# Moving the residual additions of the final layer-norm tail, for all but the first group, from the Vector engine to GpSimd

A Trainium2 kernel in raw Bass, reviewed for correctness before it was run.

## The reference

~~~python
import numpy as np
import jax
import jax.numpy as jnp
def _softmax(x, axis=-1):
    return jax.nn.softmax(x, axis=axis)
def _gelu(x):
    return jax.nn.gelu(x, approximate=True)
def _silu(x):
    return jax.nn.silu(x)
def _sigmoid(x):
    return jax.nn.sigmoid(x)
def _layernorm(x, axis=-1, eps=1e-05):
    m = jnp.mean(x, axis=axis, keepdims=True)
    v = jnp.var(x, axis=axis, keepdims=True)
    return (x - m) / jnp.sqrt(v + eps)
def _scatter_add(tgt, idx, src, axis=0):
    return tgt.at[idx].add(src)
def _segment_sum(src, seg, n):
    return jax.ops.segment_sum(src, seg, n)
kernel_name = 'mk_xattn_seq_d1_seqx_r8_fe7c05'
def setup_inputs(seed: int=0):
    np.random.seed(seed)
    _w = jnp.asarray
    def _rec_inputs():
        import jax
        import jax.numpy as jnp
        _rk = jax.random.key(seed)
        x = -0.0002928 + 1 * jax.random.normal(jax.random.fold_in(_rk, 1), (16, 128, 128), jnp.float32)
        _lenS = 128 - jax.random.randint(jax.random.fold_in(_rk, 7), (16,), 0, max(1, 128 // 4) + 1, jnp.int32)
        _lenS2 = 77 - jax.random.randint(jax.random.fold_in(_rk, 8), (16,), 0, max(1, 77 // 4) + 1, jnp.int32)
        _ctx_1024P = jax.random.normal(jax.random.fold_in(_rk, 11), (16, 16, 128), jnp.float32)
        _ctx_1024c = jax.random.dirichlet(jax.random.fold_in(_rk, 511), 0.3 * jnp.ones((16,), jnp.float32), (16, 77))
        _ctx_1024t = jnp.einsum('bsk,bkd->bsd', _ctx_1024c, _ctx_1024P)
        _ctx_1024t = _ctx_1024t * jax.lax.rsqrt(jnp.mean(jnp.square(_ctx_1024t)) + 1e-12) * 0.953939
        ctx_1024 = -1.39393e-06 + 0.999914 * (_ctx_1024t + 0.3 * jax.random.normal(jax.random.fold_in(_rk, 611), (16, 77, 128), jnp.float32))
        return (x, ctx_1024)
    x, ctx_1024 = _rec_inputs()
    def _L0_xattn_setup():
        import jax, jax.numpy as jnp
        import numpy as np
        B, S, SE, D, H, FF, E, K = (2, 256, 256, 128, 16, 512, 8, 2)
        HD = D // H
        def _layernorm(x, g, b):
            m = x.mean(-1, keepdims=True)
            v = ((x - m) ** 2).mean(-1, keepdims=True)
            return (x - m) / jnp.sqrt(v + 1e-05) * g + b
        def _attn(q_in, k_in, v_in, wq, bq, wk, bk, wv, bv, wo, bo, causal):
            Bq, Sq, Dm = q_in.shape
            Sk = k_in.shape[1]
            Q = (q_in @ wq + bq).reshape(Bq, Sq, H, HD)
            Kp = (k_in @ wk + bk).reshape(Bq, Sk, H, HD)
            V = (v_in @ wv + bv).reshape(Bq, Sk, H, HD)
            scores = jnp.einsum('bqhd,bkhd->bhqk', Q, Kp) / jnp.sqrt(jnp.float32(HD))
            if causal:
                mask = jnp.tril(jnp.ones((Sq, Sk), bool))
                scores = jnp.where(mask, scores, -jnp.inf)
            a = jax.nn.softmax(scores, axis=-1)
            o = jnp.einsum('bhqk,bkhd->bqhd', a, V).reshape(Bq, Sq, Dm)
            return o @ wo + bo
        def _moe(x, rw, rb, w1, b1, w2, b2):
            T = x.shape[0] * x.shape[1]
            xf = x.reshape(T, D)
            router_weights = jax.nn.softmax(xf @ rw + rb, axis=-1)
            topw, topi = jax.lax.top_k(router_weights, K)
            topw = jax.nn.softmax(topw, axis=-1)
            combine = jnp.zeros((T, E), xf.dtype).at[jnp.arange(T)[:, None], topi].add(topw)
            h = jax.nn.gelu(jnp.einsum('td,edf->etf', xf, w1) + b1[:, None, :], approximate=False)
            eo = jnp.einsum('etf,efd->etd', h, w2) + b2[:, None, :]
            out = jnp.einsum('etd,te->td', eo, combine)
            return out.reshape(x.shape)
        key = jax.random.key(seed)
        ks = jax.random.split(key, 32)
        w = lambda k, shape: jax.random.normal(k, shape, jnp.float32) * 0.02
        inp = {'x': jax.random.normal(ks[0], (B, S, D), jnp.float32), 'encoder_output': jax.random.normal(ks[1], (B, SE, D), jnp.float32), 'sa_wq': w(ks[2], (D, D)), 'sa_bq': jnp.zeros((D,), jnp.float32), 'sa_wk': w(ks[3], (D, D)), 'sa_bk': jnp.zeros((D,), jnp.float32), 'sa_wv': w(ks[4], (D, D)), 'sa_bv': jnp.zeros((D,), jnp.float32), 'sa_wo': w(ks[5], (D, D)), 'sa_bo': jnp.zeros((D,), jnp.float32), 'ca_wq': w(ks[6], (D, D)), 'ca_bq': jnp.zeros((D,), jnp.float32), 'ca_wk': w(ks[7], (D, D)), 'ca_bk': jnp.zeros((D,), jnp.float32), 'ca_wv': w(ks[8], (D, D)), 'ca_bv': jnp.zeros((D,), jnp.float32), 'ca_wo': w(ks[9], (D, D)), 'ca_bo': jnp.zeros((D,), jnp.float32), 'ln1_g': jnp.ones((D,), jnp.float32), 'ln1_b': jnp.zeros((D,), jnp.float32), 'ln2_g': jnp.ones((D,), jnp.float32), 'ln2_b': jnp.zeros((D,), jnp.float32), 'ln3_g': jnp.ones((D,), jnp.float32), 'ln3_b': jnp.zeros((D,), jnp.float32), 'router_w': w(ks[10], (D, E)), 'router_b': jnp.zeros((E,), jnp.float32), 'e_w1': w(ks[11], (E, D, FF)), 'e_b1': jnp.zeros((E, FF), jnp.float32), 'e_w2': w(ks[12], (E, FF, D)), 'e_b2': jnp.zeros((E, D), jnp.float32)}
        return inp
    _L0_xattn_all = _L0_xattn_setup()
    _L0_xattn_in = {k: v for k, v in _L0_xattn_all.items() if k in ('sa_wq', 'sa_bq', 'sa_wk', 'sa_bk', 'sa_wv', 'sa_bv', 'sa_wo', 'sa_bo', 'ca_wq', 'ca_bq', 'ca_wk', 'ca_bk', 'ca_wv', 'ca_bv', 'ca_wo', 'ca_bo', 'ln1_g', 'ln1_b', 'ln2_g', 'ln2_b', 'ln3_g', 'ln3_b', 'router_w', 'router_b', 'e_w1', 'e_b1', 'e_w2', 'e_b2')}
    del _L0_xattn_all
    return {'x': x, 'ctx_1024': ctx_1024, 'L0_xattn_sa_wq': _L0_xattn_in['sa_wq'], 'L0_xattn_sa_bq': _L0_xattn_in['sa_bq'], 'L0_xattn_sa_wk': _L0_xattn_in['sa_wk'], 'L0_xattn_sa_bk': _L0_xattn_in['sa_bk'], 'L0_xattn_sa_wv': _L0_xattn_in['sa_wv'], 'L0_xattn_sa_bv': _L0_xattn_in['sa_bv'], 'L0_xattn_sa_wo': _L0_xattn_in['sa_wo'], 'L0_xattn_sa_bo': _L0_xattn_in['sa_bo'], 'L0_xattn_ca_wq': _L0_xattn_in['ca_wq'], 'L0_xattn_ca_bq': _L0_xattn_in['ca_bq'], 'L0_xattn_ca_wk': _L0_xattn_in['ca_wk'], 'L0_xattn_ca_bk': _L0_xattn_in['ca_bk'], 'L0_xattn_ca_wv': _L0_xattn_in['ca_wv'], 'L0_xattn_ca_bv': _L0_xattn_in['ca_bv'], 'L0_xattn_ca_wo': _L0_xattn_in['ca_wo'], 'L0_xattn_ca_bo': _L0_xattn_in['ca_bo'], 'L0_xattn_ln1_g': _L0_xattn_in['ln1_g'], 'L0_xattn_ln1_b': _L0_xattn_in['ln1_b'], 'L0_xattn_ln2_g': _L0_xattn_in['ln2_g'], 'L0_xattn_ln2_b': _L0_xattn_in['ln2_b'], 'L0_xattn_ln3_g': _L0_xattn_in['ln3_g'], 'L0_xattn_ln3_b': _L0_xattn_in['ln3_b'], 'L0_xattn_router_w': _L0_xattn_in['router_w'], 'L0_xattn_router_b': _L0_xattn_in['router_b'], 'L0_xattn_e_w1': _L0_xattn_in['e_w1'], 'L0_xattn_e_b1': _L0_xattn_in['e_b1'], 'L0_xattn_e_w2': _L0_xattn_in['e_w2'], 'L0_xattn_e_b2': _L0_xattn_in['e_b2']}
def reference(x, ctx_1024, L0_xattn_sa_wq, L0_xattn_sa_bq, L0_xattn_sa_wk, L0_xattn_sa_bk, L0_xattn_sa_wv, L0_xattn_sa_bv, L0_xattn_sa_wo, L0_xattn_sa_bo, L0_xattn_ca_wq, L0_xattn_ca_bq, L0_xattn_ca_wk, L0_xattn_ca_bk, L0_xattn_ca_wv, L0_xattn_ca_bv, L0_xattn_ca_wo, L0_xattn_ca_bo, L0_xattn_ln1_g, L0_xattn_ln1_b, L0_xattn_ln2_g, L0_xattn_ln2_b, L0_xattn_ln3_g, L0_xattn_ln3_b, L0_xattn_router_w, L0_xattn_router_b, L0_xattn_e_w1, L0_xattn_e_b1, L0_xattn_e_w2, L0_xattn_e_b2):
    import jax
    import jax.numpy as jnp
    def _L0_xattn_ref(x, encoder_output, sa_wq, sa_bq, sa_wk, sa_bk, sa_wv, sa_bv, sa_wo, sa_bo, ca_wq, ca_bq, ca_wk, ca_bk, ca_wv, ca_bv, ca_wo, ca_bo, ln1_g, ln1_b, ln2_g, ln2_b, ln3_g, ln3_b, router_w, router_b, e_w1, e_b1, e_w2, e_b2):
        import jax, jax.numpy as jnp
        import numpy as np
        B, S, SE, D, H, FF, E, K = (2, 256, 256, 128, 16, 512, 8, 2)
        HD = D // H
        def _layernorm(x, g, b):
            m = x.mean(-1, keepdims=True)
            v = ((x - m) ** 2).mean(-1, keepdims=True)
            return (x - m) / jnp.sqrt(v + 1e-05) * g + b
        def _attn(q_in, k_in, v_in, wq, bq, wk, bk, wv, bv, wo, bo, causal):
            Bq, Sq, Dm = q_in.shape
            Sk = k_in.shape[1]
            Q = (q_in @ wq + bq).reshape(Bq, Sq, H, HD)
            Kp = (k_in @ wk + bk).reshape(Bq, Sk, H, HD)
            V = (v_in @ wv + bv).reshape(Bq, Sk, H, HD)
            scores = jnp.einsum('bqhd,bkhd->bhqk', Q, Kp) / jnp.sqrt(jnp.float32(HD))
            if causal:
                mask = jnp.tril(jnp.ones((Sq, Sk), bool))
                scores = jnp.where(mask, scores, -jnp.inf)
            a = jax.nn.softmax(scores, axis=-1)
            o = jnp.einsum('bhqk,bkhd->bqhd', a, V).reshape(Bq, Sq, Dm)
            return o @ wo + bo
        def _moe(x, rw, rb, w1, b1, w2, b2):
            T = x.shape[0] * x.shape[1]
            xf = x.reshape(T, D)
            router_weights = jax.nn.softmax(xf @ rw + rb, axis=-1)
            topw, topi = jax.lax.top_k(router_weights, K)
            topw = jax.nn.softmax(topw, axis=-1)
            combine = jnp.zeros((T, E), xf.dtype).at[jnp.arange(T)[:, None], topi].add(topw)
            h = jax.nn.gelu(jnp.einsum('td,edf->etf', xf, w1) + b1[:, None, :], approximate=False)
            eo = jnp.einsum('etf,efd->etd', h, w2) + b2[:, None, :]
            out = jnp.einsum('etd,te->td', eo, combine)
            return out.reshape(x.shape)
        x = _layernorm(x + _attn(x, x, x, sa_wq, sa_bq, sa_wk, sa_bk, sa_wv, sa_bv, sa_wo, sa_bo, True), ln1_g, ln1_b)
        x = _layernorm(x + _attn(x, encoder_output, encoder_output, ca_wq, ca_bq, ca_wk, ca_bk, ca_wv, ca_bv, ca_wo, ca_bo, False), ln2_g, ln2_b)
        x = _layernorm(x + _moe(x, router_w, router_b, e_w1, e_b1, e_w2, e_b2), ln3_g, ln3_b)
        return x
    x = _L0_xattn_ref(x, ctx_1024, L0_xattn_sa_wq, L0_xattn_sa_bq, L0_xattn_sa_wk, L0_xattn_sa_bk, L0_xattn_sa_wv, L0_xattn_sa_bv, L0_xattn_sa_wo, L0_xattn_sa_bo, L0_xattn_ca_wq, L0_xattn_ca_bq, L0_xattn_ca_wk, L0_xattn_ca_bk, L0_xattn_ca_wv, L0_xattn_ca_bv, L0_xattn_ca_wo, L0_xattn_ca_bo, L0_xattn_ln1_g, L0_xattn_ln1_b, L0_xattn_ln2_g, L0_xattn_ln2_b, L0_xattn_ln3_g, L0_xattn_ln3_b, L0_xattn_router_w, L0_xattn_router_b, L0_xattn_e_w1, L0_xattn_e_b1, L0_xattn_e_w2, L0_xattn_e_b2)
    return x
_drawn_inputs = setup_inputs
def setup_inputs(seed=0):
    import zlib
    import numpy as np
    out = dict(_drawn_inputs(seed))
    spreads = {'L0_xattn_sa_bq': (0.0, 0.8),
     'L0_xattn_sa_bk': (0.0, 2.0),
     'L0_xattn_sa_bv': (0.0, 0.272),
     'L0_xattn_sa_bo': (0.0, 0.1),
     'L0_xattn_ca_bq': (0.0, 2.0),
     'L0_xattn_ca_bk': (0.0, 2.0),
     'L0_xattn_ca_bv': (0.0, 0.31),
     'L0_xattn_ca_bo': (0.0, 0.1),
     'L0_xattn_ln1_g': (1.0, 0.2),
     'L0_xattn_ln1_b': (0.0, 0.1),
     'L0_xattn_ln2_g': (1.0, 0.2),
     'L0_xattn_ln2_b': (0.0, 0.1),
     'L0_xattn_ln3_g': (1.0, 0.2),
     'L0_xattn_ln3_b': (0.0, 0.1),
     'L0_xattn_router_b': (0.0, 0.1),
     'L0_xattn_e_b1': (0.0, 0.516),
     'L0_xattn_e_b2': (0.0, 0.1)}
    factors = {'L0_xattn_sa_wq': 8.0,
     'L0_xattn_sa_wk': 8.0,
     'L0_xattn_sa_wv': 4.454,
     'L0_xattn_ca_wq': 8.0,
     'L0_xattn_ca_wk': 8.0}
    for name, (base, spread) in spreads.items():
        noise = np.random.default_rng([zlib.crc32(name.encode()), seed]).standard_normal(out[name].shape)
        drawn = base * np.exp(spread * noise) if base else spread * noise
        out[name] = jnp.asarray(drawn.astype(out[name].dtype))
    for name, factor in factors.items():
        out[name] = (out[name] * factor).astype(out[name].dtype)
    return out
~~~

## The kernel before

This version passed the check below.

Parts that the change does not touch are left out, as marked.

~~~python
from contextlib import ExitStack
import numpy as np
import concourse.bass as bass
from concourse import mybir
F32, F32R, BF16, I32 = mybir.dt.float32, mybir.dt.float32r, mybir.dt.bfloat16, mybir.dt.int32
ALU, ACT, AX = mybir.AluOpType, mybir.ActivationFunctionType, mybir.AxisListType
P = 128
HEADS, HD = 16, 8
GROUPS, J = 4, 4
EPS = 1e-5
EXPERTS, TOPK = 8, 2
CONSTS = 3 * P + GROUPS
ROWS_AHEAD = 8
ROW = P + 2
class Attention:
    def __init__(self, name, keys, w):
        self.name, self.keys, self.w = name, keys, w
        self.kpad = keys + keys % 2
        self.causal = name == "sa"
class Router:
    pass
class SlotTable:
# ... lines 23 to 34 left out
def expert_constants(tokens, slots):
    e, e9, m, s = np.arange(EXPERTS), np.arange(EXPERTS + 1), np.arange(tokens // P), np.arange(slots)
    parts = [EXPERTS - e, e * tokens, m * P, (e[None, :] < e9[:, None]).ravel(), s, e9, e9 * tokens, s * P]
    return np.tile(np.concatenate(parts).astype(np.float32)[None, :], (P, 1))
# ... lines 39 to 48 left out
def build(nc, x, ctx_1024, sa, ca, moe, out, consts, expert_consts, rows_of_results):
    B, S, D = x.shape
    T_ALL = B * S
    F = moe["w1"].shape[2]
    FC = F // P
    SLOTS = slot_count(T_ALL)
    SC = ctx_1024.shape[1]
    PAIRS = B // 2
    KNOWN = PAIRS - 2
    EARLY = full_tiles_at_least(KNOWN * 2 * P)
    LATE = SLOTS - EARLY
    SCALE = float(HD) ** -0.5
    stack = ExitStack()
    with stack:
        def sb(name, shape, dt=F32):
            return stack.enter_context(nc.sbuf_tensor(name, shape, dt))
        def sem(name):
            return stack.enter_context(nc.semaphore(name))
        bank = [stack.enter_context(nc.psum_tensor(f"bank{n}", [P, 512], F32)) for n in range(8)]
        ACT_BANK, DVE_BANK = 6, 7
# ... lines 69 to 77 left out
        falling, region, tile_starts, below, slot_no, expert_no, region9, slot_rows = (
            ecst[:, int(a):int(b)] for a, b in zip(cut[:-1], cut[1:]))
        residual = sb("residual", [P, B, D])
        rw = sb("router_w", [D, EXPERTS])
        late_rows = sb("late_rows", [P, EXPERTS + EXPERTS * D + 2 * D])
# ... lines 83 to 85 left out
        dispatched = nc.dram_tensor("dispatched", [(EXPERTS + 1) * T_ALL, ROW], F32).ap()
        results = nc.dram_tensor("results", [TOPK * T_ALL, D], F32).ap()
# ... lines 88 to 110 left out
        def kind(name, keys, w):
# ... lines 112 to 126 left out
            if k.causal:
                with nc.sbuf_tensor(f"{name}_qm", [P, J, GROUPS, 2 * P], F32R) as k.qm, nc.sbuf_tensor(f"{name}_km", [P, J, GROUPS * 2 * keys + 2], F32R) as k.km:
# ... lines 129 to 186 left out
        SA = kind("sa", S, sa)
        CA = kind("ca", SC, ca)
        KINDS = (SA, CA)
        MOE = Slots()
# ... lines 191 to 193 left out
        ROUTER_OPS = 32
        SELECTED = 19
        tb = SlotTable()
        EARLY_OPS, KEPT_OPS, LATE_OPS = 13, 4, 14
# ... lines 198 to 206 left out
        AHEAD = ROWS_AHEAD
        RING = EARLY
# ... lines 209 to 219 left out
        TN = 4
        TAIL = B // TN
        yy = [SA.pt_all[:, c * B * D:(c + 1) * B * D].rearrange("p (b d) -> p b d", b=B) for c in range(2)]
        y3, o3 = yy
        bs3, off3, ba3, ve3, rs3 = sb("bs3", [P, B, 9]), sb("off3", [P, B]), sb("ba3", [P, B, 2]), sb("ve3", [P, B]), sb("rs3", [P, B])
        s_yy = [sem(f"yy{q}") for q in range(TAIL)]
        s_off3, s_y3a, s_y3, s_bs3, s_ba3, s_rs3, s_xn3, s_g3, s_o3 = (sem("t_" + n) for n in "off3 y3a y3 bs3 ba3 rs3 xn3 g3 o3".split())
        s_out, s_spread0, s_pool_ones = sem("s_out"), sem("s_spread0"), sem("pool_ones")
        s_spread, s_cast = sem("spread_ready"), sem("constants_cast")
        SETUP = 12
# ... lines 230 to 232 left out
        ORDER = [
# ... lines 234 to 265 left out
        FINAL = [
# ... lines 267 to 325 left out
        FIRST_ITERATION = -max(o[3] for o in ORDER)
# ... lines 327 to 343 left out
        def _(sp):
# ... lines 345 to 350 left out
            for k in KINDS:
# ... lines 352 to 354 left out
                sp.dma_start(k.rows[:, :], k.w["rows"].rearrange("(o d) -> o d", o=1).to_broadcast([P, 4 * D])).then_inc(k.s_rows, 16)
            sp.dma_start(residual[:, :, :], x.rearrange("b p d -> p b d")).then_inc(s_residual, 16)
            def turn(k, p, u):
                if k.causal and after_pair(p):
# ... lines 359 to 371 left out
            def spread_keys(k, p, u):
# ... lines 373 to 379 left out
                for j in range(J):
                    whole = slice(32 * j, 32 * j + 32)
                    sp.dma_start(k.km[whole, j, 0:GROUPS * 2 * k.keys].bitcast(F32), k.ku[whole, :, :].rearrange("r g n -> r (g n)").bitcast(F32)).then_inc(k.s_bdk, 16)
            def spread_terms(k, p, u):
# ... lines 384 to 390 left out
                for j in range(J):
                    rows = slice(32 * j + 8, 32 * j + 32)
                    sp.dma_start(k.qm[rows, j].rearrange("r g n -> r (g n)").bitcast(F32), k.qu[rows, :, :].rearrange("r g n -> r (g n)").bitcast(F32)).then_inc(k.s_bdq, 16)
            sp.dma_start(rw[:, :], moe["rw"]).then_inc(s_late, 16)
# ... lines 395 to 399 left out
            SPARE = -(-(SLOTS * P - TOPK * T_ALL) // (2 * P)) * 2 * P
# ... lines 401 to 427 left out
            for n in range(SLOTS - AHEAD, SLOTS):
                scattered(sp, n)
            for q in range(TAIL):
                for c in range(TOPK):
                    src = results[c * T_ALL:(c + 1) * T_ALL, :].rearrange("(p b) d -> p b d", p=P)
                    sp.dma_start(yy[c][:, TN * q:TN * q + TN, :], src[:, TN * q:TN * q + TN, :]).then_inc(s_yy[q], 16)
            for q in range(TAIL):
                sp.wait_ge(s_o3, TN * (q + 1))
                sp.dma_start(out[TN * q:TN * q + TN].rearrange("b p d -> p b d"), o3[:, TN * q:TN * q + TN, :]).then_inc(s_out, 16)
            sp.wait_ge(s_out, 16 * TAIL)
        @block.tensor
        def _(pe):
# ... lines 440 to 635 left out
        def _(act):
# ... lines 637 to 678 left out
            def shift(k, p, u):
# ... lines 680 to 684 left out
                for j in range(J):
                    rows = slice(32 * j, 32 * j + 8)
                    src = bank[home_of(p)[k, "shift", u][0]][rows, 0:P].rearrange("r (o n) -> r o n", o=1).to_broadcast([8, GROUPS, P])
                    act.copy(k.qm[rows, j, :, P * u:P * u + P], src).then_inc(k.s_sha, 1)
# ... lines 689 to 741 left out
            slots((lambda n: slot_hidden(MOE, n, 0), 0))
            for q in range(TAIL):
                act.wait_ge(s_off3, q + 1)
                act.wait_ge(s_rs3, q + 1)
                act.wait_ge(s_y3, q + 1)
                for b in range(TN * q, TN * q + TN):
                    act.activation(y3[:, b, :], y3[:, b, :], ACT.Identity, bias=off3[:, b:b + 1], scale=rs3[:, b:b + 1]).then_inc(s_xn3, 1)
        @block.vector
        def _(dve):
# ... lines 751 to 769 left out
            def rest(b, bias, h, l, w):
                return dve.scalar_tensor_tensor(out=l[:, 0:w], in0=bank[b][:, 0:w], scalar=bias[:, :], in1=h[:, 0:w].bitcast(F32),
                                                op0=ALU.add, op1=ALU.subtract)
            def project(k, p, u):
                dve.wait_ge(k.s_hq, p + 1)
# ... lines 775 to 777 left out
            def project_keys(k, p, u):
                dve.wait_ge(k.s_hk, p + 1)
                if after_pair(p):
                    dve.wait_ge(k.s_rk_ps, p * 2)
                rest(home_of(p)[k, "project_keys", u][0], k.bk, k.hk, k.lk, 2 * k.keys).then_inc(k.s_lk, 1)
            def spread_keys(k, p, u):
                dve.wait_ge(k.s_rk_ps, p * 2 + u + 1)
                if after_pair(p):
                    dve.wait_ge(k.s_s2_ps, p * 8)
                    dve.wait_ge(k.s_bdk, p * 64)
                n = 2 * k.keys
                dve.tensor_tensor(k.ku[:, 2 * u:2 * u + 2, :], bank[home_of(p)[k, "spread_keys", u][0]][:, :].rearrange("r (g n) -> r g n", g=2)[:, :, 0:n],
                                  kones[:, 2 * u:2 * u + 2].rearrange("r (g o) -> r g o", o=1).to_broadcast([P, 2, n]), ALU.add).then_inc(k.s_ku, 1)
            def values(k, p, u):
                dve.wait_ge(k.s_v_ps, p + 1)
                if not after_pair(p):
                    dve.wait_ge(k.s_rows, 16)
                if after_pair(p):
                    dve.wait_ge(k.s_u_ps, p * 4)
                for_all = k.bv[0:k.keys, :].rearrange("n (o g c) -> n o g c", o=1, g=GROUPS).to_broadcast([k.keys, 2, GROUPS, 32])
                dve.tensor_tensor(k.vo[:, :, :, 0:32], bank[home_of(p)[k, "values", u][0]][0:k.keys, 0:2 * P].rearrange("n (b g c) -> n b g c", b=2, g=GROUPS),
                                  for_all, ALU.add).then_inc(k.s_vo, 1)
            def scores(k, p, part):
                u, half = divmod(part, 2)
                if after_pair(p) and half == 0:
                    dve.wait_ge(k.s_mm, (p - 1) * 2 + u + 1)
                for g in (2 * half, 2 * half + 1):
                    dve.wait_ge(k.s_s1_ps, p * 8 + 4 * u + g + 1)
                    dve.tensor_reduce(k.nm[:, u, g, :], bank[home_of(p)[k, "scores", u][g % 2]][:, :].rearrange("q (j n) -> q j n", j=J)[:, :, 0:k.keys],
                                      AX.X, ALU.max, negate=True).then_inc(k.s_nm, 1)
            def shift(k, p, u):
                if after_pair(p):
                    dve.wait_ge(k.s_mt_ps, (p - 1) * 2 + u + 1)
                dve.wait_ge(k.s_nm, p * 8 + 4 * u + 4)
                nm = k.nm[:, u].rearrange("q g j -> q j g")
                dve.tensor_copy(k.mm[:, u, :, 0:4], nm).then_inc(k.s_mmh, 1)
                dve.wait_ge(k.s_mmh, p * 2 + u + 1)
                dve.tensor_tensor(k.mm[:, u, :, 4:8], nm, k.mm[:, u, :, 0:4].bitcast(F32), ALU.subtract).then_inc(k.s_mm, 1)
            def restore(k, p, part):
                u, half = divmod(part, 2)
                if after_pair(p) and half == 0:
                    dve.wait_ge(k.s_on, (p - 1) * 4 + 2 * u + 2)
                    dve.wait_ge(k.s_ot_ps, (p - 1) * 2 + u + 1)
                h = half
                dve.wait_ge(k.s_t_ps, p * 4 + 2 * u + h + 1)
                t = bank[home_of(p)[k, "mix", u][h]][:, :]
                sums = t.rearrange("q (j s r) -> q s j r", j=J, s=2)[:, :, :, 32]
                dve.reciprocal(k.rd[:, u, h], sums).then_inc(k.s_rd, 1)
                dve.wait_ge(k.s_rd, p * 4 + 2 * u + h + 1)
                vals = bass.AP(t.tensor, t.offset, [list(t.ap[0]), [64, 2], [P + HD, J], [1, HD]])
                dve.tensor_tensor(k.on[:, u, 64 * h:64 * h + 64].rearrange("q (s j d) -> q s j d", s=2, j=J), vals,
                                  k.rd[:, u, h].rearrange("q s (j o) -> q s j o", o=1).to_broadcast([P, 2, J, HD]), ALU.mult).then_inc(k.s_on, 1)
            def norm(k, p, u):
                n = p * 2 + u + 1
                dve.wait_ge(k.s_w_ps, n)
                if not k.causal:
                    dve.wait_ge(SA.s_xr, n)
                elif not after_pair(p):
                    dve.wait_ge(s_pool_setup, 4)
                if after_pair(p):
                    dve.wait_ge(k.s_xn, n - 2)
                dve.tensor_tensor(k.y[:, u, :], bank[home_of(p)[k, "norm", u][0]][:, 0:D], residual[:, bass.ds(p * 2 + u, 1), :].rearrange("q o d -> q (o d)"), ALU.add).then_inc(k.s_y, 1)
                dve.wait_ge(k.s_y, n)
                dve.bn_stats(k.bs[:, u, 0:6], k.y[:, u, :]).then_inc(k.s_bs, 1)
                dve.wait_ge(k.s_bs, n)
                if after_pair(p):
                    dve.wait_ge(k.s_rs, n - 2)
                dve.bn_aggr(k.ba[:, u, :], k.bs[:, u, :]).then_inc(k.s_ba, 1)
                dve.wait_ge(k.s_ba, n)
                dve.scalar_tensor_tensor(out=k.xn[:, u, :], in0=k.y[:, u, :], scalar=k.ba[:, u, 0:1], in1=k.g, op0=ALU.subtract, op1=ALU.mult).then_inc(k.s_xn, 1)
                dve.wait_ge(k.s_xn, n)
                dve.wait_ge(k.s_rs, n)
                if after_pair(p):
                    dve.wait_ge(CA.s_xt_ps, p) if k.causal else dve.wait_ge(r.s_xt_ps, p)
                    if not k.causal:
                        dve.wait_ge(r.s_xe1, p)
                    dve.wait_ge(k.s_xr, n - 2)
                dve.scalar_tensor_tensor(out=k.x1[:, u, :], in0=k.xn[:, u, :], scalar=k.rs[:, u:u + 1], in1=k.b, op0=ALU.mult, op1=ALU.add).then_inc(k.s_x1, 1)
            done = [0]
            def routed(p, ins):
                done[0] = done[0] % ROUTER_OPS + 1
                ins.then_inc(r.s_rt, 1)
                dve.wait_ge(r.s_rt, p * ROUTER_OPS + done[0])
            def wide(t):
                return t[:, :].rearrange("q (v o) -> q v o", o=1).to_broadcast([P, 2, EXPERTS])
            def each(t):
                return t.rearrange("q (o e) -> q o e", o=1).to_broadcast([P, 2, EXPERTS])
            def gate(k, p, u):
                if not after_pair(p):
                    dve.wait_ge(s_late, 64)
                dve.wait_ge(r.s_lg_ps, p + 1)
                if after_pair(p):
                    dve.wait_ge(r.s_disp, p * 64)
                    dve.wait_ge(r.s_rank_ps, p)
                routed(p, dve.tensor_tensor(r.lg[:, :, :], bank[home_of(p)[k, "route", u][1]][:, 0:2 * EXPERTS].rearrange("q (v e) -> q v e", v=2), each(rb), ALU.add))
                routed(p, dve.tensor_reduce(r.nmx[:, :], r.lg[:, :, :], AX.X, ALU.max, negate=True))
                routed(p, dve.tensor_tensor(r.ls[:, :, :], r.lg[:, :, :], wide(r.nmx), ALU.add))
            def largest(p, prob, best, eq, key, km, oh):
                routed(p, dve.tensor_reduce(best[:, :], prob[:, :, :], AX.X, ALU.max))
                routed(p, dve.tensor_tensor(eq[:, :, :], prob[:, :, :], wide(best), ALU.is_equal))
                routed(p, dve.tensor_tensor(key[:, :, :], eq[:, :, :], each(falling), ALU.mult))
                routed(p, dve.tensor_reduce(km[:, :], key[:, :, :], AX.X, ALU.max))
                routed(p, dve.tensor_tensor(oh[:, :, :], each(falling), wide(km), ALU.is_equal))
            def choose(k, p, u):
                dve.wait_ge(r.s_exp, p * 2 + 1)
                routed(p, dve.tensor_reduce(r.sm[:, :], r.exl[:, :, :], AX.X, ALU.add))
                routed(p, dve.reciprocal(r.rsm[:, :], r.sm[:, :]))
                routed(p, dve.tensor_tensor(r.p[:, :, :], r.exl[:, :, :], wide(r.rsm), ALU.mult))
                largest(p, r.p, r.p1, r.eq, r.key, r.km, r.oh1)
            def second(k, p, u):
                routed(p, dve.scalar_tensor_tensor(out=r.pm[:, :, :], in0=r.oh1[:, :, :], scalar=-2.0, in1=r.p[:, :, :], op0=ALU.mult, op1=ALU.add))
                largest(p, r.pm, r.p2, r.eq2, r.key2, r.km2, r.oh2)
                routed(p, dve.tensor_tensor(r.sel[:, :, :], r.oh1[:, :, :], r.oh2[:, :, :], ALU.add))
                routed(p, dve.tensor_tensor(r.acc[:, 1, :], r.acc[:, 0, :], r.sel[:, 0, :], ALU.add))
                assert done[0] == SELECTED, done[0]
                routed(p, dve.tensor_tensor(r.d[:, :], r.p2[:, :], r.p1[:, :], ALU.subtract))
            def place(k, p, u):
                dve.wait_ge(r.s_exp, p * 2 + 2)
                routed(p, dve.tensor_scalar(r.den[:, :], r.ed[:, :], 1.0, None, ALU.add))
                routed(p, dve.reciprocal(r.w1[:, :], r.den[:, :]))
                tile = lambda c, col: r.sent[:, :, c, col]
                routed(p, dve.tensor_tensor(tile(1, ROW - 1), r.ed[:, :], r.w1[:, :], ALU.mult))
                routed(p, dve.tensor_copy(tile(0, ROW - 1), r.w1[:, :]))
            def number(k, p, u):
                dve.wait_ge(r.s_rank_ps, p + 1)
                routed(p, dve.tensor_tensor(r.base[:, :, :], bank[home_of(p)[k, "place", u][0]][:, 0:2 * EXPERTS].rearrange("q (v e) -> q v e", v=2), each(region), ALU.add))
                assert done[0] == SELECTED + 6, done[0]
                routed(p, dve.tensor_tensor(r.t1[:, :, :], r.base[:, :, :], r.oh1[:, :, :], ALU.mult))
                routed(p, dve.tensor_tensor(r.t2[:, :, :], r.base[:, :, :], r.oh2[:, :, :], ALU.mult))
                routed(p, dve.tensor_reduce(r.pos[:, 0, :], r.t1[:, :, :], AX.X, ALU.add))
                routed(p, dve.tensor_reduce(r.pos[:, 1, :], r.t2[:, :, :], AX.X, ALU.add))
                routed(p, dve.tensor_tensor(r.acc[:, 0, :], r.acc[:, 1, :], r.sel[:, 1, :], ALU.add))
                routed(p, dve.tensor_copy(r.row[:, :, :], r.pos[:, :, :].rearrange("q c v -> q v c")))
                routed(p, dve.tensor_copy(r.sent[:, :, :, P].bitcast(I32), rows_sb[:, bass.ds(p * 2, 2), :]))
                assert done[0] == ROUTER_OPS, done[0]
            tables = [0]
            def listed(ins):
                tables[0] += 1
                ins.then_inc(s_table, 1)
                dve.wait_ge(s_table, tables[0])
            row0 = lambda t, a, b, inner=True: (t.rearrange("q (o n) -> q o n", o=1) if inner else t.rearrange("q (n o) -> q n o", o=1)).to_broadcast([1, a, b])
            def tiles_of(known):
                listed(dve.tensor_scalar(tb.count[:, :], bank[DVE_BANK][0:1, 0:EXPERTS], float(1 - P) if known else 0.0, None, ALU.add))
                listed(dve.tensor_tensor(tb.full[:, :, :], row0(tb.count[:, :], EXPERTS, T_ALL // P, False), row0(tile_starts[0:1], EXPERTS, T_ALL // P), ALU.is_gt))
                listed(dve.tensor_reduce(tb.tiles[:, :], tb.full[:, :, :], AX.X, ALU.add))
            def slots_of(n0, n, base):
                listed(dve.tensor_tensor(tb.before[:, :, :], row0(tb.tiles[:, :], E9, EXPERTS), below[0:1].rearrange("q (a b) -> q a b", a=E9), ALU.mult))
                listed(dve.tensor_reduce(tb.first[:, :], tb.before[:, :, :], AX.X, ALU.add))
                listed(dve.tensor_tensor(tb.past[:, 0:n, :], row0(slot_no[0:1, 0:n], n, EXPERTS, False), row0(tb.first[:, 1:E9], n, EXPERTS), ALU.is_ge))
                listed(dve.tensor_reduce(tb.expert[:, 0:n], tb.past[:, 0:n, :], AX.X, ALU.add))
                listed(dve.tensor_scalar(slot_expert_i[:, n0:n0 + n], tb.expert[:, 0:n], float(EXPERTS - 1), None, ALU.min))
                listed(dve.scalar_tensor_tensor(out=tb.shift[:, :], in0=tb.first[:, :], scalar=-float(P), in1=base, op0=ALU.mult, op1=ALU.add))
                listed(dve.tensor_tensor(tb.one[:, 0:n, :], row0(tb.expert[:, 0:n], n, E9, False), row0(expert_no[0:1], n, E9), ALU.is_equal))
                listed(dve.tensor_tensor(tb.prod[:, 0:n, :], tb.one[:, 0:n, :], row0(tb.shift[:, :], n, E9), ALU.mult))
                listed(dve.tensor_reduce(tb.start[:, 0:n], tb.prod[:, 0:n, :], AX.X, ALU.add))
                listed(dve.tensor_tensor(slot_row_i[:, n0:n0 + n], tb.start[:, 0:n], slot_rows[0:1, 0:n], ALU.add))
            def table(k, n, u):
                dve.wait_ge(s_counts, n + 1)
                if n == 1:
                    tiles_of(False)
                    listed(dve.tensor_tensor(tb.tiles[:, :], tb.tiles[:, :], tb.used[:, :], ALU.subtract))
                    slots_of(EARLY, LATE, tb.base[:, :])
                    assert tables[0] == EARLY_OPS + KEPT_OPS + LATE_OPS
                    return
                tiles_of(True)
                slots_of(0, EARLY, region9[0:1])
                assert tables[0] == EARLY_OPS
                listed(dve.tensor_scalar(tb.capped[:, :], tb.first[:, :], float(EARLY), None, ALU.min))
                listed(dve.tensor_tensor(tb.used[:, :], tb.capped[:, 1:E9], tb.capped[:, 0:EXPERTS], ALU.subtract))
                listed(dve.tensor_copy(tb.base[:, :], region9[0:1]))
                listed(dve.scalar_tensor_tensor(out=tb.base[:, 0:EXPERTS], in0=tb.used[:, :], scalar=float(P), in1=region9[0:1, 0:EXPERTS], op0=ALU.mult, op1=ALU.add))
                assert tables[0] == EARLY_OPS + KEPT_OPS
            expert_of = {}
            def slot_turn(k, n, u):
                if n == 0:
                    dve.wait_ge(s_w1, 16)
                    dve.wait_ge(SA.s_u_ps, PAIRS * 4)
                expert = expert_of[n] = dve.value_load(slot_expert_i[0:1, n:n + 1], min_val=0, max_val=EXPERTS - 1)
                dve.wait_ge(s_xst_ps, n + 1)
                if n >= 2:
                    dve.wait_ge(s_h_ps, (n - 2) * 2 + 2)
                dve.tensor_copy(xsT[n % 2][:, :], bank[slot_bank(n)[0]][:, 0:P]).then_inc(s_xst, 1)
                dve.tensor_copy(w1_now[n % 2], w1[:, bass.ds(expert, 1), :].rearrange("d o f -> d (o f)")).then_inc(s_w1_now, 1)
            def slot_output(k, n, u):
                b, v = n % 2, n % AHEAD
                expert = expert_of.pop(n)
                dve.wait_ge(s_o_ps, n + 1)
                if n >= 2:
                    dve.wait_ge(s_ys, n - 1)
                if n >= AHEAD:
                    scattered(dve, n - AHEAD)
                dve.tensor_tensor(yb[b][:, :], bank[slot_bank(n)[2]][:, 0:D], b2[:, bass.ds(expert, 1), :].rearrange("q o d -> q (o d)"), ALU.add).then_inc(s_yb, 1)
                dve.wait_ge(s_yb, n + 1)
                dve.tensor_scalar(ys[v], yb[b][:, :], xs[n % RING][:, ROW - 1:ROW], None, ALU.mult).then_inc(s_ys, 1)
            dve.wait_ge(s_pool_ones, 2)
            dve.wait_ge(s_setup, SETUP)
            iterations({"gate": gate, "choose": choose, "second": second, "place": place, "number": number, "project": project, "project_keys": project_keys, "spread_keys": spread_keys, "values": values, "scores": scores, "shift": shift, "restore": restore, "norm": norm, "table": table, "slot_turn": slot_turn, "slot_output": slot_output})
            slots((lambda n: slot_turn(MOE, n, 0), 2), (lambda n: slot_output(MOE, n, 0), 0))
            def add_and_measure(q):
                t = slice(TN * q, TN * q + TN)
                dve.wait_ge(s_yy[q], 32)
                dve.tensor_tensor(y3[:, t, :], yy[0][:, t, :], residual[:, t, :], ALU.add).then_inc(s_y3a, 1)
                dve.wait_ge(s_y3a, q + 1)
                dve.tensor_tensor(y3[:, t, :], y3[:, t, :], yy[1][:, t, :], ALU.add).then_inc(s_y3, 1)
                dve.wait_ge(s_y3, q + 1)
                for b in range(TN * q, TN * q + TN):
                    dve.bn_stats(bs3[:, b, 0:6], y3[:, b, :]).then_inc(s_bs3, 1)
                for b in range(TN * q, TN * q + TN):
                    dve.wait_ge(s_bs3, b + 1)
                    dve.bn_aggr(ba3[:, b, :], bs3[:, b, :]).then_inc(s_ba3, 1)
            def offset(q):
                t = slice(TN * q, TN * q + TN)
                dve.wait_ge(s_ba3, TN * (q + 1))
                dve.wait_ge(s_rs3, q + 1)
                dve.scalar_tensor_tensor(out=off3[:, t], in0=ba3[:, t, 0], scalar=-1.0, in1=rs3[:, t], op0=ALU.mult, op1=ALU.mult).then_inc(s_off3, 1)
            def times_gamma(q):
                t = slice(TN * q, TN * q + TN)
                dve.wait_ge(s_xn3, TN * (q + 1))
                dve.tensor_tensor(y3[:, t, :], y3[:, t, :], g3[:, :].rearrange("q (o d) -> q o d", o=1).to_broadcast([P, TN, D]), ALU.mult).then_inc(s_g3, 1)
            def plus_beta(q):
                t = slice(TN * q, TN * q + TN)
                dve.wait_ge(s_g3, q + 1)
                dve.tensor_tensor(o3[:, t, :], y3[:, t, :], beta3[:, :].rearrange("q (o d) -> q o d", o=1).to_broadcast([P, TN, D]), ALU.add).then_inc(s_o3, TN)
            for q in range(TAIL + 2):
                if q < TAIL:
                    add_and_measure(q)
                if 1 <= q <= TAIL:
                    offset(q - 1)
                if q >= 2:
                    times_gamma(q - 2)
                    plus_beta(q - 2)
        @block.gpsimd
        def _(pool):
            pool.memset(half[:, :], -0.5).then_inc(s_pool_setup, 1)
            pool.memset(SA.km[:, :, :].bitcast(F32), 0.0).then_inc(SA.s_zero, 1)
            pool.memset(CA.qm[:, :, :, :].bitcast(F32), 0.0).then_inc(CA.s_zero, 1)
            pool.memset(CA.km[:, :, :].bitcast(F32), 0.0).then_inc(CA.s_zero, 1)
            pool.wait_ge(SA.s_ku, 2)
            pool.wait_ge(SA.s_rows, 16)
            pool.wait_ge(CA.s_rows, 16)
            pool.wait_ge(s_residual, 16)
            pool.tensor_tensor(residual[:, :, :], residual[:, :, :], SA.bo[:, :].rearrange("p (o d) -> p o d", o=1).to_broadcast([P, B, D]), ALU.add).then_inc(s_pool_setup, 3)
            def weights(k, p, part):
                if not k.causal:
                    return
                u, half = divmod(part, 2)
                for g in (2 * half, 2 * half + 1):
                    n = p * 8 + 4 * u + g + 1
                    pool.wait_ge(k.s_ex, n)
                    blockg = k.pt[u][:, 512 * g:512 * g + 512]
                    pool.affine_select(out=blockg, in_=blockg, compare_op=ALU.is_ge, fill=0.0, base=0,
                                       pattern=[[0, J], [1, P]], channel_multiplier=-1).then_inc(k.s_pm, 1)
            def norm(k, p, u):
                n = p * 2 + u + 1
                pool.wait_ge(k.s_ba, n)
                if after_pair(p):
                    pool.wait_ge(k.s_x1, n - 2)
                pool.tensor_tensor(k.rs[:, u:u + 1], k.ba[:, u, 1:2], half[:, :], ALU.pow).then_inc(k.s_rs, 1)
                pool.wait_ge(k.s_x1, n)
                if k.causal:
                    pool.tensor_tensor(residual[:, bass.ds(p * 2 + u, 1), :].rearrange("q o d -> q (o d)"), k.x1[:, u, :], CA.bo[:, :], ALU.add).then_inc(k.s_xr, 1)
                else:
                    pool.tensor_copy(residual[:, bass.ds(p * 2 + u, 1), :].rearrange("q o d -> q (o d)"), k.x1[:, u, :]).then_inc(k.s_xr, 1)
            def number(k, p, u):
                pool.wait_ge(s_filled, p * 32 + 32)
                pool.wait_ge(r.s_rt, p * ROUTER_OPS + ROUTER_OPS)
                pool.wait_ge(r.s_xe1, p + 1)
                pool.wait_ge(CA.s_xr, p * 2 + 2)
                for v in range(2):
                    for c in range(TOPK):
                        pool.indirect_dma_start(out=dispatched, out_offset=bass.IndirectOffsetOnAxis(ap=r.row[:, v, c:c + 1], axis=0),
                                                in_=r.sent[:, v, c, :], in_offset=None).then_inc(r.s_disp, 16)
            def slot_output(k, n, u):
                pool.wait_ge(s_ys, n + 1)
                pool.indirect_dma_start(out=results, out_offset=bass.IndirectOffsetOnAxis(ap=xs[n % RING][:, P:P + 1].bitcast(I32), axis=0),
                                        in_=ys[n % AHEAD], in_offset=None, bounds_check=TOPK * T_ALL - 1, oob_is_err=False).then_inc(s_scatter[n % AHEAD], 16)
            iterations({"number": number, "weights": weights, "norm": norm, "slot_output": slot_output})
            slots((lambda n: slot_output(MOE, n, 0), 0))
            def deviation(q):
                pool.wait_ge(s_ba3, TN * (q + 1))
                t = slice(TN * q, TN * q + TN)
                pool.tensor_tensor(rs3[:, t], ba3[:, t, 1], half[:, :].to_broadcast([P, TN]), ALU.pow).then_inc(s_rs3, 1)
            for q in range(TAIL):
                deviation(q)
def kernel(**inputs):
    import concourse.bacc as bacc
    from concourse.bass_utils import run_bass_kernel_spmd
    nc = bacc.Bacc("TRN2", target_bir_lowering=False, num_devices=1)
    arrays = {}
    def given(name, a):
        a = np.ascontiguousarray(a)
        arrays[f"in_{name}"] = a
        return nc.dram_tensor(f"in_{name}", a.shape, mybir.dt.from_np(a.dtype), kind="ExternalInput").ap()
    x, ctx = given("x", inputs["x"]), given("ctx", inputs["ctx_1024"])
    layer = lambda name: given(name, inputs["L0_xattn_" + name])
    def packed(a, norm):
        get = lambda n: inputs[f"L0_xattn_{n}"]
        columns = [get(f"{a}_{n}") for n in ("wq", "wk", "wv", "wo")] + [get(f"{a}_{n}")[:, None] for n in ("bq", "bk")]
        rows = [get(f"{a}_bv"), get(f"{a}_bo"), get(f"{norm}_g"), get(f"{norm}_b")]
        return {"square": given(f"{a}_square", np.concatenate(columns, axis=1)), "rows": given(f"{a}_rows", np.concatenate(rows))}
    sa, ca = (packed(a, l) for a, l in (("sa", "ln1"), ("ca", "ln2")))
    moe = dict(rw=layer("router_w"), w1=layer("e_w1"), b1=layer("e_b1"), w2=layer("e_w2"),
               rows=given("late_rows", np.concatenate([inputs["L0_xattn_" + n].ravel() for n in ("router_b", "e_b2", "ln3_g", "ln3_b")])))
    tokens = x.shape[0] * x.shape[1]
    consts = given("shape_constants", shape_constants())
    expert_consts = given("expert_constants", expert_constants(tokens, slot_count(tokens)))
    rows = given("result_rows", result_rows(x.shape[0]))
    out = nc.dram_tensor("out", x.shape, F32, kind="ExternalOutput").ap()
    build(nc, x, ctx, sa, ca, moe, out, consts, expert_consts, rows)
    return run_bass_kernel_spmd(nc, [arrays], core_ids=[0]).results[0]["out"]
~~~

## The change

The last stage adds the two expert results and the residual, then normalises four groups of four token tiles. The Vector engine is its busiest engine, so the first addition (`yy[0] + residual`) of groups 1 to 3 goes to GpSimd, which otherwise only computes `rs3`. GpSimd adds group q+1 before it computes the deviation of group q, so its result is ready when the Vector engine reaches that group. Group 0 stays on the Vector engine, where nothing can be hidden, and `s_y3a` still signals each finished addition.

~~~diff
--- before.py
+++ after.py
@@ -974,10 +974,11 @@
             iterations({"gate": gate, "choose": choose, "second": second, "place": place, "number": number, "project": project, "project_keys": project_keys, "spread_keys": spread_keys, "values": values, "scores": scores, "shift": shift, "restore": restore, "norm": norm, "table": table, "slot_turn": slot_turn, "slot_output": slot_output})
             slots((lambda n: slot_turn(MOE, n, 0), 2), (lambda n: slot_output(MOE, n, 0), 0))
             def add_and_measure(q):
                 t = slice(TN * q, TN * q + TN)
-                dve.wait_ge(s_yy[q], 32)
-                dve.tensor_tensor(y3[:, t, :], yy[0][:, t, :], residual[:, t, :], ALU.add).then_inc(s_y3a, 1)
+                if q == 0:
+                    dve.wait_ge(s_yy[q], 32)
+                    dve.tensor_tensor(y3[:, t, :], yy[0][:, t, :], residual[:, t, :], ALU.add).then_inc(s_y3a, 1)
                 dve.wait_ge(s_y3a, q + 1)
                 dve.tensor_tensor(y3[:, t, :], y3[:, t, :], yy[1][:, t, :], ALU.add).then_inc(s_y3, 1)
                 dve.wait_ge(s_y3, q + 1)
                 for b in range(TN * q, TN * q + TN):
@@ -1056,9 +1057,15 @@
             def deviation(q):
                 pool.wait_ge(s_ba3, TN * (q + 1))
                 t = slice(TN * q, TN * q + TN)
                 pool.tensor_tensor(rs3[:, t], ba3[:, t, 1], half[:, :].to_broadcast([P, TN]), ALU.pow).then_inc(s_rs3, 1)
+            def plus_residual(q):
+                t = slice(TN * q, TN * q + TN)
+                pool.wait_ge(s_yy[q], 32)
+                pool.tensor_tensor(y3[:, t, :], yy[0][:, t, :], residual[:, t, :], ALU.add).then_inc(s_y3a, 1)
             for q in range(TAIL):
+                if q + 1 < TAIL:
+                    plus_residual(q + 1)
                 deviation(q)
 def kernel(**inputs):
     import concourse.bacc as bacc
     from concourse.bass_utils import run_bass_kernel_spmd
~~~

## The check

The check is the build for the chip, then a run in the instruction-level simulator with its race detector on. The run must end, and the outputs must be finite and agree with the reference within bounds. The ways it can end:

A. it passes
B. a data race: two accesses to the same memory (SBUF, PSUM or DRAM) that nothing orders, a PSUM bank conflict among them
C. a semaphore race: a wait that different increments can meet, or an increment or clear that is not ordered with a wait and can change what the wait sees
D. deadlock or hang: instructions wait on each other for ever, whether the build finds the cycle, the simulator stops, or the run times out
E. NaN or inf turns up in an output or on the way
F. wrong values: finite, but they differ from the reference by more than the check allows
G. a read of memory that was never written or still holds another tile's data, or an access out of bounds
H. the build refuses the kernel: no space, an operand or instruction that the hardware rules do not allow, or a check of the builder such as low-precision accumulation
I. the chip stops the program with an error

## The review, before the run

**`s_y3a` (riskiest).** Before the change, all four increments came from the Vector engine in program order, so `dve.wait_ge(s_y3a, q + 1)` named exactly the addition of group q. Now group 0 is added by the Vector engine and groups 1 to 3 by GpSimd, and both engines increment the same semaphore.

GpSimd's tail runs plus_residual(1), deviation(0), plus_residual(2), deviation(1), plus_residual(3), deviation(2), deviation(3).

- Wait for 1 (q = 0): the intended increment is the Vector engine's own. GpSimd's plus_residual(1) is gated only by `pool.wait_ge(s_yy[1], 32)` and by GpSimd's earlier work. No line orders it after the Vector engine's group 0 addition or after this wait. Either increment can bring the count to 1.
- Wait for 2 (q = 1): the pair is normally {Vector 0, GpSimd 1}. The alternative {GpSimd 1, GpSimd 2} needs deviation(0) first, which waits `s_ba3` for 4. Those increments come from the Vector engine after it has worked on group 0, so this alternative is closed.
- Waits for 3 and 4: plus_residual(3) follows deviation(1), which needs `s_ba3` at 8. These waits are determined in the same way.

The wait for 1 is therefore ambiguous. If plus_residual(1) meets it, the in-place `y3 + yy[1]` of group 0 may read `y3[:, 0:4, :]` before the first Vector addition has landed. Both instructions run on the Vector engine, but program order there does not make a read after a write safe. The Trainium skill's page "VectorE: DVE Perf Modes" says such a pair needs a semaphore, and the kernel waits after each dependent step for that reason.

In likely timing the group 0 loads land first. They are two transfers of 256 KiB issued ahead of group 1's, and the Vector addition takes 512 elements per partition, well under a microsecond. The values would probably be right. That is luck of timing, since completion of `s_yy[0]` and `s_yy[1]` carries no order into the two engines' additions. A detector that checks which increments can meet a wait should object here.

**`s_yy[q]`.** Two loads of 16 each, waited for at 32 in full. For q ≥ 1 only GpSimd waits. The Vector engine's read of `yy[1]` is covered through GpSimd's increment and the wait for q + 1. Safe.

**`residual`.** GpSimd wrote it last in `norm`, incrementing `CA.s_xr`. For the last pair `pool.wait_ge(CA.s_xr, p * 2 + 2)` in `number` reaches 16, so GpSimd's own later read is ordered. Safe.

**`y3`/`yy` overlap.** `y3` is `yy[0]`, so the addition is elementwise in place with identical patterns. Group q+1 is disjoint from the groups the Vector and Scalar engines touch meanwhile. Reuse of `SA.pt_all` is governed by the unchanged loads. Safe.

**Deadlock.** SP issues all `yy` loads before its first wait on `s_o3`. plus_residual(q + 1) precedes deviation(q), and plus_residual(2) needs only deviation(0), which needs only group 0. The Vector engine's add_and_measure(1) needs plus_residual(1), which depends on no later Vector step. No cycle.

**Legality and numerics.** GpSimd touches only SBUF, and the fp32 `tensor_tensor` over `[P, 4, 128]` has the form it already uses for the residual bias. Operand order and dtype are unchanged. Shapes and bounds are fine: q runs 1 to 3 and t covers tiles 4 to 15.

**Least trust:** `dve.wait_ge(s_y3a, q + 1)` at q = 0, against the unordered increment in `plus_residual(1)`. A separate semaphore for GpSimd's additions, with its own counts, would close it.

Chances: A 13%, B 9%, C 73%, D 1%, E 1%, F 1%, G 1%, H 1%, I 0%.

Forecast: C.

## The result

The version failed with a semaphore race.

~~~text
SemaphoreRace: Pool (I-12320) increments semaphore 240:t_y3a from 1 to 2 and is not ordered after DVE (I-11653)'s wait for it >= 1, which can be met by DVE (I-11651) (incremented it to 1) and also by this update: on hardware the wait may pass after either.
~~~

## The repair

A later version passed the same check. Against the failing version:

~~~diff
--- before.py
+++ after.py
@@ -971,22 +971,24 @@
                 dve.tensor_scalar(ys[v], yb[b][:, :], xs[n % RING][:, ROW - 1:ROW], None, ALU.mult).then_inc(s_ys, 1)
             dve.wait_ge(s_pool_ones, 2)
             dve.wait_ge(s_setup, SETUP)
             iterations({"gate": gate, "choose": choose, "second": second, "place": place, "number": number, "project": project, "project_keys": project_keys, "spread_keys": spread_keys, "values": values, "scores": scores, "shift": shift, "restore": restore, "norm": norm, "table": table, "slot_turn": slot_turn, "slot_output": slot_output})
             slots((lambda n: slot_turn(MOE, n, 0), 2), (lambda n: slot_output(MOE, n, 0), 0))
             def add_and_measure(q):
                 t = slice(TN * q, TN * q + TN)
                 if q == 0:
                     dve.wait_ge(s_yy[q], 32)
-                    dve.tensor_tensor(y3[:, t, :], yy[0][:, t, :], residual[:, t, :], ALU.add).then_inc(s_y3a, 1)
-                dve.wait_ge(s_y3a, q + 1)
+                    dve.tensor_tensor(y3[:, t, :], yy[0][:, t, :], residual[:, t, :], ALU.add).then_inc(s_y3, 1)
+                    dve.wait_ge(s_y3, 1)
+                else:
+                    dve.wait_ge(s_y3a, q)
                 dve.tensor_tensor(y3[:, t, :], y3[:, t, :], yy[1][:, t, :], ALU.add).then_inc(s_y3, 1)
-                dve.wait_ge(s_y3, q + 1)
+                dve.wait_ge(s_y3, q + 2)
                 for b in range(TN * q, TN * q + TN):
                     dve.bn_stats(bs3[:, b, 0:6], y3[:, b, :]).then_inc(s_bs3, 1)
                 for b in range(TN * q, TN * q + TN):
                     dve.wait_ge(s_bs3, b + 1)
                     dve.bn_aggr(ba3[:, b, :], bs3[:, b, :]).then_inc(s_ba3, 1)
             def offset(q):
                 t = slice(TN * q, TN * q + TN)
                 dve.wait_ge(s_ba3, TN * (q + 1))
                 dve.wait_ge(s_rs3, q + 1)
~~~

## Why

The fault is that `s_y3a` has increments from two engines, and nothing orders one of them after a wait that counts them.

In the failing version the Vector engine increments it once, under `if q == 0:`. GpSimd increments it three times, in `plus_residual(1)` to `plus_residual(3)`. The waits are still `dve.wait_ge(s_y3a, q + 1)`, numbered as if every increment came from one engine in group order.

**The message, counted out.** The only wait for `>= 1` is the one at q = 0, so I-11653 carries that wait. The Vector engine has a single increment, so I-11651 is the group 0 addition `yy[0] + residual`. The increment from 1 to 2 comes from Pool. With the Vector engine's one increment already counted, it is Pool's first, so I-12320 is `plus_residual(1)`.

**Why nothing orders it.** GpSimd's tail calls `plus_residual(1)` before `deviation(0)`. Within that call the only wait is `pool.wait_ge(s_yy[q], 32)` with q = 1, which says that the group 1 loads have landed. The first wait that depends on the Vector engine's tail is `pool.wait_ge(s_ba3, TN * (q + 1))` in `deviation(0)`, and it comes after the increment. So GpSimd's increment may come before or after the Vector engine's. In this run it came second. The tool objects because "on hardware the wait may pass after either".

If GpSimd's came first, the wait at q = 0 would pass on it. The next instruction adds `yy[1]` in place to `y3[:, t, :]` and would no longer be held for the group 0 addition that writes that slice.

**What the repair cures.** The group 0 addition now ends in `.then_inc(s_y3, 1)` and is followed by `dve.wait_ge(s_y3, 1)`. Only the Vector engine increments `s_y3`, so that wait has one possible source. `s_y3a` is left to GpSimd alone, and `dve.wait_ge(s_y3a, q)` renumbers its waits to 1, 2 and 3 for groups 1 to 3. Each wait counts the increments of one engine in program order. This is a cure: both dependences stay guarded, each by its own semaphore.

`dve.wait_ge(s_y3, q + 2)` is bookkeeping that the cure needs. `s_y3` now receives five increments instead of four, and group q's second addition brings it to q + 2. Had q + 1 stayed, `bn_stats` of group 0 could have started after the first addition alone.

**One line the repair leaves.** ScalarE still has `act.wait_ge(s_y3, q + 1)`, which is now met one increment early. It does no harm. Two lines before it, `act.wait_ge(s_off3, q + 1)` needs `s_off3` at q + 1, and `offset(q)` waits for `s_ba3`, whose increments come after the Vector engine's own wait for q + 2.

Moving the additions to GpSimd was sound in itself. The repair keeps `plus_residual` and its place in the loop unchanged.

**Not settled.** The tool's output shows one finding. It does not show whether the failing version would have given correct values, or whether the later waits on `s_y3a` would also have been reported.

## On a chip

It could do harm, though probably seldom: if GpSimd's increment arrived first, the Vector engine's in-place addition for group 0 could start while the earlier addition was still in its pipeline, and part of `y3` could be read stale. This rests on the code and on the Trainium skill's page "VectorE: DVE Perf Modes", which reports stale data for a same-engine read after write with no semaphore; no chip run is shown. The group 0 loads are issued first, so the usual timing favours the right order, but no line enforces it.

## The review in hindsight

The review was right. The deciding step was to list the waits of GpSimd's tail in code order and find that plus_residual(1) is "gated only by `pool.wait_ge(s_yy[1], 32)` and by GpSimd's earlier work", while the first wait that depends on the Vector engine's tail stands in deviation(0), after the increment. It then asked, for each wait value, which sets of increments could reach it, and found that the wait for 1 had two. The tool named the same wait and the same pair of engines.

It also kept apart two questions that are easily merged: whether the values would be right in likely timing, and whether the wait has a single meaning. Answering the first with "probably" did not lead it to forecast a pass. Its suggested remedy, a separate semaphore with its own counts for GpSimd's additions, is what the repair does.

No flaw in the deciding argument shows. Its finding that the waits for 3 and 4 are determined is neither confirmed nor contradicted, because the one report shown concerns the wait for 1.

## What to carry to other kernels

When part of a loop's work moves to another engine, list every increment of the semaphores it carries along. A wait for n that was exact with one incrementing engine can become ambiguous with two: for each wait, check whether an increment that it should not count could arrive before one that it should. Where one could, giving each producing engine its own semaphore is a cure; then recount every wait on both the old and the new one, including those on third engines. Load completions that usually arrive in order do not order the engines that wait for them.
